# A change to a kernel

A Trainium2 kernel in raw Bass. Each change is traced through the code before it is run; then its result is given, and at the end why.

## The inputs

The reference program's inputs, by name, type and shape:

~~~text
L0_attn_a_hidden_states: float32 [2, 512, 512]
L0_attn_a_q_codes: int32 [512, 4096]
L0_attn_a_q_scales: float32 [4, 4096]
L0_attn_a_k_codes: int32 [512, 1024]
L0_attn_a_k_scales: float32 [4, 1024]
L0_attn_a_v_codes: int32 [512, 1024]
L0_attn_a_v_scales: float32 [4, 1024]
L0_attn_a_o_codes: int32 [4096, 512]
L0_attn_a_o_scales: float32 [32, 512]
L0_attn_b_Wq: float32 [512, 512]
L0_attn_b_Wk: float32 [512, 128]
L0_attn_b_Wv: float32 [512, 128]
L0_attn_b_Wo: float32 [512, 512]
L0_ffn_gate_w: float32 [8, 512]
L0_ffn_lora_A: float32 [8, 64, 512]
L0_ffn_lora_B: float32 [8, 512, 64]
~~~

## The kernel

This version passes the check below. Parts that the changes do not touch are left out, as marked.

~~~python
from contextlib import ExitStack
import numpy as np
import concourse.bass as bass
from concourse import mybir
F32 = mybir.dt.float32
F16 = mybir.dt.float16
BF16 = mybir.dt.bfloat16
I32 = mybir.dt.int32
U32 = mybir.dt.uint32
ALU = mybir.AluOpType
ACT = mybir.ActivationFunctionType
AX = mybir.AxisListType.X
P = 128
B, S, D = 2, 512, 512
TOK = B * S
NT = TOK // P
# ... lines 17 to 19 left out
A_HEADS, KV_HEADS, A_HD = 32, 8, 128
# ... lines 21 to 25 left out
X_UP = 2.0 ** 10
W_UP = 2.0 ** 10
PROJ_DN = 2.0 ** -18
PROJ_DN_B = 2.0 ** -15
P_UP = 2.0 ** 15
MASKED = -1e30
S_OFF = [0, P, 3 * P, 6 * P]
TRI = 10 * P
S_BANK = [(0, 0), (1, 0), (0, P), (2, 0)]
S_ORDER = (0, 2, 1, 3)
S_PLACE = {0: 0, 2: 1, 1: 2, 3: 3}
BANK_PLACES = ((0, 2), (2, 3), (3, 4))
P_BLOCKS = 20
P_STEP = 6
HI_AT = [15, 10, 5, 0]
LO_AT = [4, 3, 2, 1]
LO_STEP = 5
A_ORDER = (3, 0, 2, 1)
# ... lines 44 to 65 stand in the diff
HALF = NT // 2
GATE_BANK = [5, 7]
MT_BANK = [2, 0]
CTX_BANK = 5
B_PT_BANK = [[3, 4, 7], [3, 6, 7]]
LOTS = (("lora_a", "gate", "lora_b"), ("b_q", "b_kv", "b_o"))
WEIGHTS = LOTS[0] + LOTS[1]
W_COLS = {"lora_a": KT * EXPERTS * RANK, "lora_b": KT * D, "b_q": KT * D, "b_kv": KT * 2 * KV_HEADS * B_HD,
# ... lines 74 to 92 stand in the diff
    ctx = ExitStack()
    with ctx:
        def sb(name, shape, dt):
            return ctx.enter_context(nc.sbuf_tensor(name, shape, dt))
        def sem(name):
            return ctx.enter_context(nc.semaphore(name))
        bank = [ctx.enter_context(nc.psum_tensor(f"bank{i}", [P, 512], F32)) for i in range(8)]
        x = sb("x", [P, NT, D], F32)
        xt_hi = sb("xt_hi", [P, KT, TOK], F16)
        xt_lo = sb("xt_lo", [P, KT, TOK], F16)
        xn = sb("xn", [P, 2, D], F32)
        ident = sb("ident", [P, P], F32)
        ident_h = sb("ident_h", [P, P], F16)
        ident_b = sb("ident_b", [P, P], BF16)
        mask_f = sb("mask_f", [P, P], F32)
        mask_b = sb("mask_b", [P, P], BF16)
        cos_b = sb("cos_b", [P, ST, B_HD // 2], F32)
        sin_b = sb("sin_b", [P, ST, 2, B_HD // 2], F32)
# ... lines 111 to 166 left out
        rt2 = sa("rt2", [P, 2, S], F32)
# ... lines 168 to 176 left out
        raw = {"lora_a": qcode_f.rearrange("p g n -> p (g n)"), "lora_b": qscale[:].rearrange("p g n -> p (g n)"),
# ... lines 178 to 239 left out
        q_w, kv_w, o_w = sem("q_w"), sem("kv_w"), sem("o_w")
        proj_ps, proj_read, rot_ready, rothi_done, rot_done, vhi_done = (sem(n) for n in (
            "proj_ps", "proj_read", "rot_ready", "rothi_done", "rot_done", "vhi_done"))
# ... lines 243 to 245 left out
        ctx_ps, ctxhi_done, ctx_done, o_ps, o_added = (sem(n) for n in (
            "ctx_ps", "ctxhi_done", "ctx_done", "o_ps", "o_added"))
# ... lines 248 to 316 left out
        def _(pool):
# ... lines 318 to 335 left out
            def deq_kv(j, i, n):
                pool.wait_ge(kv_code, j + 1)
                pool.wait_ge(d_wscale["kv"], 32 * j + 32)
                flat = lambda a: a[:, i].rearrange("p g n -> p (g n)")
                dequant(n, flat(kvcode_f), flat(kvscale), flat(wkv_hi), flat(wkv_lo)).then_inc(kv_w, 1)
            def deq_q(j, h, n):
                pool.wait_ge(q_code, j + 1)
                pool.wait_ge(d_wscale["q"], 16 * j + 16)
                c = slice(h * P, (h + 1) * P)
                dequant(n, qcode_f[:, :, c], qscale[:, :, c], wq_hi[:, :, c], wq_lo[:, :, c]).then_inc(q_w, 1)
            def deq_o(j, half, g, n):
                pool.wait_ge(o_code, j + 1)
                pool.wait_ge(d_wscale["o"], 16 * j + 16)
                dequant(n, ocode_f[:, g], oscale[:, g], wo_hi[:, half, g], wo_lo[:, half, g]).then_inc(o_w, 1)
            def rope_add(j, name):
                u = ROT_OF[PROJ_AT[name]]
                pool.wait_ge(proj_read, 12 * j + PROJ_AT[name] + 1)
                pool.tensor_tensor(rt1[:, u % 2], rt1[:, u % 2], rt2[:, u % 2], ALU.add).then_inc(rot_ready, 1)
            def rope_lo(j, name):
                u = ROT_OF[PROJ_AT[name]]
                kind, i = name
                hi, lo = (k_hi, k_lo) if kind == "k" else (q_hi, q_lo)
                pool.wait_ge(rothi_done, 10 * j + u + 1)
# ... lines 359 to 399 stand in the diff
            ln_rsqrt(0, ST + 1)
            deq_q(0, 0, 1)
            ln_rsqrt(0, ST + 2)
# ... lines 403 to 408 stand in the diff
                group(2 * i + 2, 0, False)
            group(KV_HEADS - 1, 1, True)
            def largest(lot):
                c = slice(lot * 3, lot * 3 + 3)
                pool.wait_ge(amaxw_done[lot], 3)
                pool.partition_all_reduce(pow_w[:, c], amax_w[:, c], P, bass.bass_isa.ReduceOp.max
                                          ).then_inc(redw[lot], 1)
            def w_low(n, part, parts):
                pool.wait_ge(whi_done, WEIGHTS.index(n) + 1)
                w = W_COLS[n] // parts
                c = slice(part * w, (part + 1) * w)
                pool.tensor_tensor(w_lo[n][:, c], raw[n][:, c], w_hi[n][:, c], ALU.subtract).then_inc(wlo_done, 1)
            largest(0)
            for t in range(ST):
                ln_rsqrt(1, t)
            w_low("lora_a", 0, 1)
            w_low("gate", 0, 1)
# ... lines 426 to 442 left out
            w_low("lora_b", 0, 1)
# ... lines 444 to 490 left out
        def _(act):
# ... lines 492 to 511 left out
            def rope_hi(j, name):
                u = ROT_OF[PROJ_AT[name]]
                kind, i = name
                act.wait_ge(rot_ready, 10 * j + u + 1)
                act.activation((k_hi if kind == "k" else q_hi)[:, i], rt1[:, u % 2], ACT.Copy).then_inc(rothi_done, 1)
# ... lines 517 to 547 left out
            def probs_high(j, s, first=False):
                act.wait_ge(rden_done, 8 * j + s + 1)
                if not (first and s < 2):
                    act.wait_ge(d_turned[s % 2], 64 * j + 16 * (s // 2))
                for c, i in enumerate(A_ORDER):
                    act.activation(p_row[:, s % 2, HI_AT[i]:HI_AT[i] + P_STEP * i + 1:P_STEP], turned_back(i, s),
                                   ACT.Copy, scale=rden[:, s % 2, c:c + 1]).then_inc(phi_done, 1)
            def ctx_high(j, kind, s):
                act.wait_ge(ctx_ps, 8 * j + s + 1)
                act.activation(ctx_hi[:, s], bank[ring_bank(kind, s)][:], ACT.Copy, scale=1.0 / P_UP
                               ).then_inc(ctxhi_done, 1)
            def next_kv_q(j, last):
                act.wait_ge(kv_w, 2 * j + 2)
                act.wait_ge(q_w, 4 * j + 4)
                if last:
                    for n in LOTS[0]:
                        act.dma_start(raw[n], t_in[n]).then_inc(d_raw[0], 16)
                    return
                for n in ("q", "kv"):
                    load_codes(act, n, j + 1)
                    load_scales(act, n, j + 1)
            def next_o(j, last):
                act.wait_ge(o_w, 4 * j + 4)
                if last:
                    for n in LOTS[1]:
                        act.dma_start(raw[n], t_in[n]).then_inc(d_raw[1], 16)
                    return
# ... lines 575 to 626 stand in the diff
            group(KV_HEADS - 1, False, True)
            ctx_high(KV_HEADS - 1, "cc", 6)
            ctx_high(KV_HEADS - 1, "cc", 7)
            def w_scale(n):
                i = WEIGHTS.index(n)
                act.wait_ge(invw_done[i // 3], 1)
                act.activation(raw[n], raw[n], ACT.Copy, scale=inv_w[:, i:i + 1]).then_inc(w_scaled, 1)
            def w_high(n):
                act.wait_ge(w_scaled, WEIGHTS.index(n) + 1)
                act.activation(w_hi[n][:], raw[n], ACT.Copy).then_inc(whi_done, 1)
            for n in LOTS[0]:
                w_scale(n)
                w_high(n)
            beside = [(w, n) for n in LOTS[1] for w in (w_scale, w_high)]
            def m_high(m, src_scale):
                act.wait_ge(mt_ps, m + 1)
                act.activation(mt_hi[:, m % 2], bank[MT_BANK[m % 2]][:],
# ... lines 644 to 691 left out
            def k_out(t):
# ... lines 693 to 698 left out
                for e in range(2):
                    for f in range(2):
                        last = act.activation(
                            kt[f * h:(f + 1) * h, :, e, f, ts],
                            bank[t_bank(5 * t + 4)][e * h:(e + 1) * h].rearrange("p (c n) -> p c n", c=4), ACT.Copy)
                last.then_inc(bt_act, 1)
# ... lines 705 to 732 left out
        @block.tensor
        def _(pe):
            def three(out_ap, a_hi, a_lo, b_hi, b_lo, k, n, stop=True):
                pe.matmul(out_ap, a_hi, b_hi, start=(k == 0), stop=False)
                pe.matmul(out_ap, a_hi, b_lo, start=False, stop=False)
                return pe.matmul(out_ap, a_lo, b_hi, start=False, stop=(stop and k == n - 1))
            def ln_t(c, t):
                i = NT * c + t
                pe.wait_ge(xn_ready, i + 1)
                if i >= 2:
                    pe.wait_ge(xt_done, i - 1)
                for k in range(KT):
                    mm = pe.transpose(bank[LN_BANK[c][t % 2]][:, k * P:(k + 1) * P],
                                      xn[:, t % 2, k * P:(k + 1) * P], ident[:])
                mm.then_inc(xt_ps, 1)
            pe.wait_ge(d_const, 16 * N_CONST)
            for t in range(NT):
# ... lines 750 to 770 stand in the diff
                    pe.wait_ge(kv_w, 2 * j + 1)
# ... lines 772 to 779 stand in the diff
                        c0 = (b * ST + t) * P
                        for g in range(KT):
                            mm = three(o_ap[:, t * P:(t + 1) * P], xt_hi[:, g, c0:c0 + P], xt_lo[:, g, c0:c0 + P],
                                       wkv_hi[:, 1, g], wkv_lo[:, 1, g], g, KT)
                else:
                    for g in range(KT):
                        hd = slice(s % GROUP * P, (s % GROUP + 1) * P)
                        a_hi, a_lo = ((wkv_hi[:, 0, g], wkv_lo[:, 0, g]) if kind == "k" else
                                      (wq_hi[:, g, hd], wq_lo[:, g, hd]))
                        mm = three(o_ap[:], a_hi, a_lo, xt_hi[:, g, cols], xt_lo[:, g, cols], g, KT)
                mm.then_inc(proj_ps, 1)
            def scores(j, s, first):
                b = s // GROUP
                n = 8 * j + s
                if s == 0:
                    pe.wait_ge(rot_done, 10 * j + ROT_OF[PROJ_AT["k", 0]] + 1)
                if s == 4:
                    pe.wait_ge(rot_done, 10 * j + ROT_OF[PROJ_AT["k", 1]] + 1)
                pe.wait_ge(rot_done, 10 * j + ROT_OF[PROJ_AT["q", s]] + 1)
                for i in A_ORDER:
                    bk, o = a_bank(i, s)
                    w = (i + 1) * P
                    if i == 3 and not (first and s < 2):
                        pe.wait_ge(plo_done, 4 * (n - 2) + 1)
                    if i == 0 and not (first and s == 0):
                        pe.wait_ge(exp_done, 4 * (n - 1) + 3)
                    if i == 1 and not (first and s == 0):
                        pe.wait_ge(rsum_down, n)
                    o_ap = bank[bk][:, o:o + w]
                    qs = slice(i * P, (i + 1) * P)
                    pe.matmul(o_ap, q_hi[:, s, qs], k_hi[:, b, 0:w], start=True, stop=False)
                    pe.matmul(o_ap, q_hi[:, s, qs], k_lo[:, b, 0:w], start=False, stop=False)
                    pe.matmul(o_ap, q_lo[:, s, qs], k_hi[:, b, 0:w], start=False, stop=False)
# ... lines 813 to 823 stand in the diff
                    n = ST - kt
                    o_ap = o_bank[:, kt * P:S]
                    hi_at, lo_at = 15 - LO_STEP * kt, ST - kt
                    hi = p_turned[:, s % 2, hi_at:hi_at + n]
                    lo = p_turned[:, s % 2, lo_at:lo_at + LO_STEP * (n - 1) + 1:LO_STEP]
                    vs = slice(kt * P, (kt + 1) * P)
                    pe.matmul(o_ap, v_hi[:, b, vs], hi, start=(kt == 0), stop=False)
# ... lines 831 to 839 stand in the diff
                ts = slice((t % ST) * P, (t % ST + 1) * P)
                for hh in range(GROUP):
# ... lines 842 to 899 stand in the diff
                    pe.wait_ge(mt_done, m - 1)
                bk = bank[MT_BANK[m % 2]]
                for k in range(KT):
                    mm = pe.transpose(bk[:, k * P:(k + 1) * P], src[:, k * P:(k + 1) * P], ident[:])
                mm.then_inc(mt_ps, 1)
            def second(m, name):
                wh = w_hi[name][:].rearrange("p (k n) -> p k n", k=KT)
                wl = w_lo[name][:].rearrange("p (k n) -> p k n", k=KT)
                pe.wait_ge(mt_done, m + 1)
                if m >= 2:
                    pe.wait_ge(y_added, m - 1)
                for k in range(KT):
                    ks = slice(k * P, (k + 1) * P)
                    mm = three(bank[6 + m % 2][:], mt_hi[:, m % 2, ks], mt_lo[:, m % 2, ks], wh[:, k], wl[:, k], k, KT)
                mm.then_inc(y_ps, 1)
            def wide(out_ap, t, name, n):
                wh = w_hi[name][:].rearrange("p (k n) -> p k n", k=KT)
# ... lines 917 to 921 left out
            def experts(ph):
# ... lines 923 to 942 left out
                for t in range(NT):
                    if t + 1 < NT:
                        turn(m0 + t + 1, hs[:, (t + 1) % 2], hs_done, f0 + t + 2)
                    elif ph == 0:
                        ln_t(2, 0)
                        ln_t(2, 1)
                    second(m0 + t, "lora_b")
# ... lines 950 to 1013 left out
            def b_transposes(n, i, i2, first, awaited):
# ... lines 1015 to 1018 left out
                for kt in (0, 1, 3, 2):
                    if kt > i:
                        continue
# ... lines 1022 to 1043 left out
            def b_group(j, first):
                for s in range(1 if first else 0, 8):
# ... lines 1046 to 1051 left out
                    elif not first:
# ... lines 1053 to 1070 left out
        def _(dve):
# ... lines 1072 to 1126 left out
            def first_q(i):
# ... lines 1128 to 1133 left out
                dve.tensor_tensor(wq_lo[:, :, c], qcode_f[:, :, c], wq_hi[:, :, c], ALU.subtract).then_inc(q_w, 1)
# ... lines 1135 to 1144 left out
                if t + 2 < NT:
                    ln_stats(0, t + 2)
                ln_lo(0, t)
                if t == ST:
                    first_q(0)
                if t + 2 < NT:
                    ln_norm(0, t + 2)
            first_q(1)
            dve.tensor_tensor(c_score[:, 0:1], pow_q[:, 0:1], pow_q[:, 1:2], ALU.mult).then_inc(chain, 1)
            dve.tensor_tensor(c_out[:], pow_q[:, 2:3], pow_q[:, 3:4], ALU.mult).then_inc(chain, 1)
            dve.wait_ge(chain, 5)
            k_a = float(A_HD ** -0.5) / 16.0
            dve.tensor_scalar(c_score[:, 1:2], c_score[:, 0:1], -k_a, None, ALU.mult).then_inc(chain, 1)
            dve.tensor_scalar(c_out[:], c_out[:], 1.0 / (4.0 * W_UP), None, ALU.mult).then_inc(chain, 1)
            dve.wait_ge(chain, 7)
            dve.tensor_scalar(c_score[:, 0:1], c_score[:, 0:1], k_a, None, ALU.mult).then_inc(chain, 1)
            def rope(j, name):
                idx = PROJ_AT[name]
                u = ROT_OF[idx]
                dve.wait_ge(proj_ps, 12 * j + idx + 1)
                if u >= 2:
                    dve.wait_ge(rot_done, 10 * j + u - 1)
                h = P // 2
                ps = bank[ring_bank(*name)]
                dve.tensor_tensor(rt2[0:h, u % 2], ps[h:P], sin_a[h:P], ALU.mult)
                dve.tensor_tensor(rt2[h:P, u % 2], ps[0:h], sin_a[0:h], ALU.mult)
                dve.tensor_tensor(rt1[:, u % 2], ps[:], cos_a[:], ALU.mult).then_inc(proj_read, 1)
            def v_low(j, b):
                dve.wait_ge(vhi_done, 2 * j + b + 1)
                dve.scalar_tensor_tensor(out=v_lo[:, b], in0=bank[ring_bank("v", b)][:], scalar=PROJ_DN,
                                         in1=v_hi[:, b], op0=ALU.mult, op1=ALU.subtract).then_inc(proj_read, 1)
            def a_max(j, s):
                n = 8 * j + s
                for c, i in enumerate(A_ORDER):
                    bk, o = a_bank(i, s)
                    if i != 2:
                        dve.wait_ge(s_ps, 3 * n + {3: 1, 0: 2, 1: 3}[i])
                    dve.tensor_reduce(smax[:, s % 2, c:c + 1], bank[bk][:, o:o + (i + 1) * P], AX,
                                      ALU.max).then_inc(smax_done, 1)
            def row_max(n, i2, ps, own):
                for bk, (c0, c1) in enumerate(BANK_PLACES):
# ... lines 1186 to 1197 left out
            def row_factors(j, s):
                n = 8 * j + s
                dve.wait_ge(exp_done, 4 * n + 4)
                dve.tensor_scalar(rsum[:, s % 2], bank[3][:, SUMS_AT:SUMS_AT + ST], 1.0 / P_UP, None, ALU.mult
                                  ).then_inc(rsum_down, 1)
                dve.wait_ge(rsum_down, n + 1)
                dve.reciprocal(rden[:, s % 2], rsum[:, s % 2]).then_inc(rden_done, 1)
            def probs_low(j, s):
                n = 8 * j + s
                for c, i in enumerate(A_ORDER):
                    dve.wait_ge(phi_done, 4 * n + c + 1)
                    dve.scalar_tensor_tensor(out=p_row[:, s % 2, LO_AT[i]:LO_AT[i] + P_STEP * i + 1:P_STEP],
                                             in0=turned_back(i, s), scalar=rden[:, s % 2, c:c + 1],
                                             in1=p_row[:, s % 2, HI_AT[i]:HI_AT[i] + P_STEP * i + 1:P_STEP],
                                             op0=ALU.mult, op1=ALU.subtract).then_inc(plo_done, 1)
            def ctx_low(j, kind, s):
                dve.wait_ge(ctxhi_done, 8 * j + s + 1)
                dve.scalar_tensor_tensor(out=ctx_lo[:, s], in0=bank[ring_bank(kind, s)][:], scalar=1.0 / P_UP,
                                         in1=ctx_hi[:, s], op0=ALU.mult, op1=ALU.subtract).then_inc(ctx_done, 1)
            def o_add(j, kind, t, last=False):
                dve.wait_ge(o_ps, NT * j + t + 1)
                dve.scalar_tensor_tensor(out=x[:, t], in0=bank[ring_bank(kind, t)][:], scalar=c_out[:, 0:1],
                                         in1=x[:, t], op0=ALU.mult, op1=ALU.add).then_inc(o_added, 1)
                if last:
                    dve.wait_ge(o_added, NT * j + t + 1)
                    ln_stats(1, t)
            def w_largest(n):
                i = WEIGHTS.index(n)
                dve.wait_ge(d_raw[i // 3], 48)
                dve.tensor_reduce(amax_w[:, i:i + 1], raw[n], AX, ALU.max,
                                  apply_absolute_value=True).then_inc(amaxw_done[i // 3], 1)
            def w_factors(lot):
                power_of_two(pow_w, inv_w, slice(3 * lot, 3 * lot + 3), redw[lot], invw_done[lot])
                p = {n: pow_w[:, i:i + 1] for i, n in enumerate(WEIGHTS)}
                if lot == 0:
                    dve.tensor_tensor(c_ffn[:], p["lora_a"], p["lora_b"], ALU.mult).then_inc(chain, 1)
                    dve.tensor_scalar(c_gate[:], p["gate"], 1.0 / (X_UP * W_UP), None, ALU.mult).then_inc(chain, 1)
                    dve.wait_ge(chain, 10)
                    dve.tensor_scalar(c_ffn[:], c_ffn[:], 1.0 / (32.0 * W_UP), None, ALU.mult).then_inc(chain, 1)
                    return
                k_b = float(B_HD ** -0.5) / 1024.0
                dve.tensor_tensor(c_score_b[:, 0:1], p["b_q"], p["b_kv"], ALU.mult).then_inc(chain, 1)
                dve.tensor_tensor(c_out_b[:], p["b_kv"], p["b_o"], ALU.mult).then_inc(chain, 1)
                dve.wait_ge(chain, 13)
                dve.tensor_scalar(c_out_b[:], c_out_b[:], 1.0 / (32.0 * W_UP), None, ALU.mult).then_inc(chain, 1)
                dve.tensor_scalar(c_score_b[:, 1:2], c_score_b[:, 0:1], -k_b, None, ALU.mult).then_inc(chain, 1)
# ... lines 1244 to 1314 stand in the diff
            group(KV_HEADS - 1, False, True)
            ctx_low(KV_HEADS - 1, "cc", 6)
            ctx_low(KV_HEADS - 1, "cc", 7)
            for t in range(ST - 1, NT):
                if t == NT - 2:
                    ln_norm(1, 0)
                    ln_norm(1, 1)
                o_add(KV_HEADS - 1, "oo", t, True)
            steps = [0]
            def step(ins):
                ins.then_inc(gate_step, 1)
                steps[0] += 1
                dve.wait_ge(gate_step, steps[0])
            pair = [P, HALF, TOP_K]
            all_e = [P, HALF, TOP_K, EXPERTS]
            def gate_choice(ph, h):
                ts = slice(h * HALF, (h + 1) * HALF)
# ... lines 1332 to 1335 left out
                for t in tiles:
                    last = dve.max(top[:, t], lg[:, t])
                step(last)
                dve.tensor_tensor(dif[:, ts], top[:, ts, 0:TOP_K], top[:, ts, 0:1].broadcast_to(pair),
                                  ALU.subtract).then_inc(dif_done, 1)
                for t in tiles:
                    last = dve.max_index(topi[:, t], top[:, t], lg[:, t])
                step(last)
# ... lines 1344 to 1378 left out
            def experts(ph, after):
# ... lines 1380 to 1382 left out
                for t in range(NT):
# ... lines 1384 to 1387 left out
                    if ph == 0 and 1 <= t < 4:
                        w_largest(LOTS[1][t - 1])
# ... lines 1390 to 1475 left out
            def b_group(j, first):
                for s in range(8):
# ... lines 1478 to 1487 left out
                    elif not first:
# ... lines 1489 to 1492 left out
            last = 8 * KV_HEADS - 1
            b_low(last, 1, False)
            b_low_piece(last, 1, 1)
            for s in (6, 7):
                b_rden(last - 7 + s, s % 2, False)
# ... lines 1498 to 1523 left out
def kernel(**inputs):
# ... lines 1525 to 1537 left out
    lora_a, lora_b = a["L0_ffn_lora_A"], a["L0_ffn_lora_B"]
    arrays = {
# ... lines 1540 to 1545 left out
        "lora_b": tiles(lora_b.transpose(0, 2, 1).reshape(EXPERTS * RANK, D)),
# ... lines 1547 to 1553 left out
    t_in = {n[3:]: nc.dram_tensor(n, v.shape, mybir.dt.from_np(v.dtype), kind="ExternalInput").ap()
            for n, v in arrays.items()}
    out = nc.dram_tensor("out", (B, S, D), F32, kind="ExternalOutput").ap()
# ... lines 1557 to 1559 left out
~~~

## The check

Each version is built for the chip and then run in the instruction-level simulator with its race detector on. The run must end, and the outputs must be finite and agree with the reference within bounds. A version can fail by a data race, a semaphore race, a deadlock, NaN or inf, wrong values, a read of memory that it has not written, or a refusal by the build. The simulator fills memory that was never written with NaN and refuses most reads of bytes that still belong to an earlier tile.

## Change 1, to the kernel above

~~~diff
--- before.py
+++ after.py
@@ -44,22 +44,22 @@
 A_TILE = {3: 0, 0: 1, 2: 2, 1: 3}
 A_BANK = {0: (2, 0), 2: (2, P), 1: (3, 0)}
 SUMS_AT = 2 * P
-PROJ = [("k", 0), ("q", 0), ("q", 1), ("q", 2), ("q", 3), ("v", 0), ("k", 1), ("q", 4), ("q", 5), ("v", 1), ("q", 6),
+PROJ = [("k", 0), ("q", 0), ("q", 1), ("q", 2), ("q", 3), ("v", 0), ("k", 1), ("q", 4), ("q", 5), ("q", 6), ("v", 1),
         ("q", 7)]
 PROJ_AT = {name: i for i, name in enumerate(PROJ)}
 V_AT = [PROJ_AT["v", b] for b in range(B)]
 ROT_AT = [i for i, (n, _) in enumerate(PROJ) if n != "v"]
 ROT_OF = {idx: u for u, idx in enumerate(ROT_AT)}
 RING_BANKS = (4, 5, 6, 7)
-RING = [("k", 0), ("q", 0),
-        ("cc", 6), ("q", 1), ("q", 2), ("oo", 3),
-        ("cc", 7), ("q", 3), ("v", 0),
-        ("c", 0), ("k", 1), ("oo", 4),
-        ("c", 1), ("q", 4), ("oo", 5), ("oo", 6),
-        ("c", 2), ("q", 5), ("oo", 7), ("v", 1),
-        ("c", 3), ("q", 6), ("q", 7),
-        ("c", 4), ("o", 0), ("o", 1),
-        ("c", 5), ("o", 2)]
+AHEAD = [("k", 0), ("q", 0), ("q", 1)]
+RING = [("q", 2), ("cc", 6), ("oo", 3),
+        ("q", 3), ("cc", 7), ("v", 0),
+        ("k", 1), ("q", 4), ("c", 0), ("oo", 4),
+        ("q", 5), ("c", 1), ("oo", 5), ("oo", 6),
+        ("q", 6), ("c", 2), ("oo", 7), ("v", 1),
+        ("q", 7), ("c", 3), ("n", ("k", 0)),
+        ("n", ("q", 0)), ("c", 4), ("o", 0), ("o", 1),
+        ("n", ("q", 1)), ("c", 5), ("o", 2)]
 assert len(RING) == 28
 T_OFF = {0: 0, 1: S, 3: S + 3 * P, 2: 2 * S}
 LN_BANK = [(0, 1), (2, 3), (3, 4), (3, 4)]
@@ -74,19 +74,29 @@
           "b_o": KT * D, "gate": KT * EXPERTS}
 QUANT = ("q", "k", "v", "o")
 QUANT_COLS = {"q": P, "k": P // 4, "v": P // 4, "o": P}
+def ring_place(kind, k):
+    return RING.index(("n", (kind, k)) if (kind, k) in AHEAD else (kind, k))
 def ring_bank(kind, k):
-    return RING_BANKS[RING.index((kind, k)) % 4]
-def ring_holder(kind, k, first=False, tail=False):
-    i = RING.index((kind, k)) - 4
-    while True:
-        back = 1 if i < 0 else 0
-        if first and back:
-            return None
-        held = RING[i % 28]
-        if (first and held[0] in ("cc", "oo")) or (tail and not back and held[0] not in ("cc", "oo")):
-            i -= 4
-            continue
-        return held[0], held[1], back
+    return RING_BANKS[ring_place(kind, k) % 4]
+def ring_holder(kind, k, place):
+    i = ring_place(kind, k) - 4
+    while i >= -28:
+        held, back = RING[i % 28], i < 0
+        before = held[0] in ("cc", "oo")
+        if place == "start":
+            there = not back and held[0] == "n"
+        elif place == "first":
+            there = held[0] == "n" if back else not before
+        elif place == "last":
+            there = back or held[0] != "n"
+        elif place == "tail":
+            there = held[0] != "n" if back else before
+        else:
+            there = True
+        if there:
+            return held[0], held[1], int(back)
+        i -= 4
+    return None
 def t_bank(unit):
     return (2, 7)[unit % 2]
 def build(nc, t_in, out):
@@ -359,41 +369,48 @@
                 pool.tensor_tensor(lo[:, i], rt1[:, u % 2], hi[:, i], ALU.subtract).then_inc(rot_done, 1)
             def group(j, half, last):
                 n0 = 10 * j + FIRST
-                rope_add(j, ("k", 0))
-                rope_add(j, ("q", 0))
-                rope_lo(j, ("k", 0))
-                rope_lo(j, ("q", 0))
-                rope_add(j, ("q", 1))
+                rope_add(j, ("q", 2))
                 deq_o(j, half, 0, n0)
-                rope_lo(j, ("q", 1))
-                rope_add(j, ("q", 2))
-                deq_o(j, half, 1, n0 + 1)
                 rope_lo(j, ("q", 2))
                 rope_add(j, ("q", 3))
-                deq_o(j, half, 2, n0 + 2)
+                deq_o(j, half, 1, n0 + 1)
                 rope_lo(j, ("q", 3))
                 rope_add(j, ("k", 1))
-                deq_o(j, half, 3, n0 + 3)
+                deq_o(j, half, 2, n0 + 2)
                 rope_lo(j, ("k", 1))
                 rope_add(j, ("q", 4))
-                if not last:
-                    deq_kv(j + 1, 0, n0 + 4)
+                deq_o(j, half, 3, n0 + 3)
                 rope_lo(j, ("q", 4))
                 rope_add(j, ("q", 5))
                 if not last:
-                    deq_q(j + 1, 0, n0 + 5)
+                    deq_kv(j + 1, 0, n0 + 4)
                 rope_lo(j, ("q", 5))
                 rope_add(j, ("q", 6))
                 if not last:
-                    deq_q(j + 1, 1, n0 + 6)
+                    deq_q(j + 1, 0, n0 + 5)
                 rope_lo(j, ("q", 6))
                 rope_add(j, ("q", 7))
                 if not last:
-                    deq_q(j + 1, 2, n0 + 7)
+                    deq_q(j + 1, 1, n0 + 6)
                 rope_lo(j, ("q", 7))
-                if not last:
-                    deq_q(j + 1, 3, n0 + 8)
-                    deq_kv(j + 1, 1, n0 + 9)
+                if last:
+                    return
+                deq_q(j + 1, 2, n0 + 7)
+                rope_add(j + 1, ("k", 0))
+                rope_add(j + 1, ("q", 0))
+                rope_lo(j + 1, ("k", 0))
+                rope_lo(j + 1, ("q", 0))
+                deq_q(j + 1, 3, n0 + 8)
+                rope_add(j + 1, ("q", 1))
+                deq_kv(j + 1, 1, n0 + 9)
+                rope_lo(j + 1, ("q", 1))
+            def start():
+                rope_add(0, ("k", 0))
+                rope_add(0, ("q", 0))
+                rope_lo(0, ("k", 0))
+                rope_lo(0, ("q", 0))
+                rope_add(0, ("q", 1))
+                rope_lo(0, ("q", 1))
             FIRST = 4
             deq_kv(0, 0, 0)
             ln_rsqrt(0, ST)
@@ -403,6 +420,7 @@
             ln_rsqrt(0, ST + 3)
             deq_q(0, 1, 2)
             deq_kv(0, 1, 3)
+            start()
             group(0, 0, False)
             with pool.Fori(0, KV_HEADS // 2 - 1) as i:
                 group(2 * i + 1, 1, False)
@@ -575,52 +593,55 @@
                 load_codes(act, "o", j + 1)
                 load_scales(act, "o", j + 1)
             def group(j, first, last):
-                rope_hi(j, ("k", 0))
-                rope_hi(j, ("q", 0))
                 a_exps(j, 0)
                 if not first:
                     ctx_high(j - 1, "cc", 6)
                 probs_high(j, 0, first)
-                rope_hi(j, ("q", 1))
+                rope_hi(j, ("q", 2))
                 next_kv_q(j, last)
                 a_exps(j, 1)
                 if not first:
                     ctx_high(j - 1, "cc", 7)
-                rope_hi(j, ("q", 2))
                 probs_high(j, 1, first)
+                rope_hi(j, ("q", 3))
                 v_high(j, 0)
-                rope_hi(j, ("q", 3))
                 a_exps(j, 2)
+                probs_high(j, 2)
+                rope_hi(j, ("k", 1))
                 ctx_high(j, "c", 0)
-                probs_high(j, 2)
                 if not last:
                     codes(j, kvcode, kvcode_f, d_code["kv"], 32 * (j + 1) + 32, kv_code)
-                rope_hi(j, ("k", 1))
                 a_exps(j, 3)
+                rope_hi(j, ("q", 4))
                 ctx_high(j, "c", 1)
                 probs_high(j, 3)
-                rope_hi(j, ("q", 4))
+                rope_hi(j, ("q", 5))
                 if not last:
                     codes(j, qcode, qcode_f, d_code["q"], 16 * (j + 1) + 16, q_code)
-                next_o(j, last)
                 a_exps(j, 4)
                 ctx_high(j, "c", 2)
                 probs_high(j, 4)
+                rope_hi(j, ("q", 6))
+                next_o(j, last)
                 v_high(j, 1)
-                rope_hi(j, ("q", 5))
                 a_exps(j, 5)
                 ctx_high(j, "c", 3)
                 probs_high(j, 5)
-                rope_hi(j, ("q", 6))
+                rope_hi(j, ("q", 7))
                 a_exps(j, 6)
                 ctx_high(j, "c", 4)
                 probs_high(j, 6)
-                rope_hi(j, ("q", 7))
                 if not last:
+                    rope_hi(j + 1, ("k", 0))
+                    rope_hi(j + 1, ("q", 0))
                     codes(j, ocode, ocode_f, d_code["o"], 16 * (j + 1) + 16, o_code)
                 a_exps(j, 7)
                 ctx_high(j, "c", 5)
                 probs_high(j, 7)
+                if not last:
+                    rope_hi(j + 1, ("q", 1))
+            for name in AHEAD:
+                rope_hi(0, name)
             group(0, True, False)
             with act.Fori(1, KV_HEADS - 1) as j:
                 group(j, False, False)
@@ -750,21 +771,22 @@
                 ln_t(0, t)
             pe.wait_ge(chain, 3)
             pe.wait_ge(xt_done, ST)
-            def ring_wait(j, kind, k, first=False, tail=False):
-                held = ring_holder(kind, k, first, tail)
+            def ring_wait(j, kind, k, place):
+                held = ring_holder(kind, k, place)
                 if held is None:
                     return
                 name, i, back = held
-                group_of = j - back - (name in ("cc", "oo"))
                 if name in ("c", "cc"):
-                    pe.wait_ge(ctx_done, 8 * group_of + i + 1)
+                    pe.wait_ge(ctx_done, 8 * (j - back - (name == "cc")) + i + 1)
                 elif name in ("o", "oo"):
-                    pe.wait_ge(o_added, NT * group_of + i + 1)
+                    pe.wait_ge(o_added, NT * (j - back - (name == "oo")) + i + 1)
+                elif name == "n":
+                    pe.wait_ge(proj_read, 12 * (j - back + 1) + PROJ_AT[i] + 1)
                 else:
-                    pe.wait_ge(proj_read, 12 * group_of + PROJ_AT[name, i] + 1)
-            def project(j, kind, s, first):
+                    pe.wait_ge(proj_read, 12 * (j - back) + PROJ_AT[name, i] + 1)
+            def project(j, kind, s, place):
                 o_ap = bank[ring_bank(kind, s)]
-                ring_wait(j, kind, s, first)
+                ring_wait(-1 if place == "start" else j - ((kind, s) in AHEAD), kind, s, place)
                 b = s if kind != "q" else s // GROUP
                 cols = slice(b * S, (b + 1) * S)
                 if (kind, s) == ("k", 0):
@@ -772,8 +794,8 @@
                 if (kind, s) == ("v", 0):
                     pe.wait_ge(kv_w, 2 * j + 2)
                 if kind == "q" and b == 0:
-                    pe.wait_ge(q_w, 4 * j + (4 if first else s + 1))
-                if (kind, s) == ("q", 0) and first:
+                    pe.wait_ge(q_w, 4 * j + (4 if place == "start" else s + 1))
+                if (kind, s) == ("q", 0) and place == "start":
                     pe.wait_ge(xt_done, NT)
                 if kind == "v":
                     for t in range(ST):
@@ -813,11 +835,11 @@
                     mm = pe.matmul(bank[bk][:, o + w - P:o + w], ident_b[:], mask_b[:], start=False, stop=True)
                     if i != 0:
                         mm.then_inc(s_ps, 1)
-            def a_pv(j, kind, s, ring_j, first=False, tail=False):
+            def a_pv(j, kind, s, ring_j, place):
                 b = s // GROUP
                 if s % GROUP == 0:
                     pe.wait_ge(proj_read, 12 * j + V_AT[b] + 1)
-                ring_wait(ring_j, kind, s, first, tail)
+                ring_wait(ring_j, kind, s, place)
                 pe.wait_ge(d_turned[s % 2], 64 * j + 16 * (s // 2) + 16)
                 o_bank = bank[ring_bank(kind, s)]
                 for kt in range(ST):
@@ -831,9 +853,9 @@
                     pe.matmul(o_ap, v_hi[:, b, vs], lo, start=False, stop=False)
                     mm = pe.matmul(o_ap, v_lo[:, b, vs], hi, start=False, stop=(kt == ST - 1))
                 mm.then_inc(ctx_ps, 1)
-            def a_out(j, half, kind, t, ring_j, first=False, tail=False):
+            def a_out(j, half, kind, t, ring_j, place):
                 b = t // ST
-                ring_wait(ring_j, kind, t, first, tail)
+                ring_wait(ring_j, kind, t, place)
                 if t == 0:
                     pe.wait_ge(o_w, 4 * j + 4)
                 pe.wait_ge(ctx_done, 8 * j + GROUP * (b + 1))
@@ -842,58 +864,63 @@
                     mm = three(bank[ring_bank(kind, t)][:], ctx_hi[:, b * GROUP + hh, ts],
                                ctx_lo[:, b * GROUP + hh, ts], wo_hi[:, half, hh], wo_lo[:, half, hh], hh, GROUP)
                 mm.then_inc(o_ps, 1)
-            def group(j, half, first):
-                project(j, "k", 0, first)
-                project(j, "q", 0, first)
+            def group(j, half, place):
+                first, last = place == "first", place == "last"
                 scores(j, 0, first)
+                project(j, "q", 2, place)
                 if not first:
-                    a_pv(j - 1, "cc", 6, j)
-                project(j, "q", 1, first)
-                project(j, "q", 2, first)
+                    a_pv(j - 1, "cc", 6, j, place)
+                    a_out(j - 1, 1 - half, "oo", 3, j, place)
+                scores(j, 1, first)
+                project(j, "q", 3, place)
                 if not first:
-                    a_out(j - 1, 1 - half, "oo", 3, j)
-                scores(j, 1, first)
+                    a_pv(j - 1, "cc", 7, j, place)
+                project(j, "v", 0, place)
+                scores(j, 2, first)
+                project(j, "k", 1, place)
+                project(j, "q", 4, place)
+                a_pv(j, "c", 0, j, place)
                 if not first:
-                    a_pv(j - 1, "cc", 7, j)
-                project(j, "q", 3, first)
-                project(j, "v", 0, first)
-                scores(j, 2, first)
-                a_pv(j, "c", 0, j, first)
-                project(j, "k", 1, first)
+                    a_out(j - 1, 1 - half, "oo", 4, j, place)
+                scores(j, 3, first)
+                project(j, "q", 5, place)
+                a_pv(j, "c", 1, j, place)
                 if not first:
-                    a_out(j - 1, 1 - half, "oo", 4, j)
-                scores(j, 3, first)
-                a_pv(j, "c", 1, j, first)
-                project(j, "q", 4, first)
+                    a_out(j - 1, 1 - half, "oo", 5, j, place)
+                    a_out(j - 1, 1 - half, "oo", 6, j, place)
+                scores(j, 4, first)
+                project(j, "q", 6, place)
+                a_pv(j, "c", 2, j, place)
                 if not first:
-                    a_out(j - 1, 1 - half, "oo", 5, j)
-                    a_out(j - 1, 1 - half, "oo", 6, j)
-                scores(j, 4, first)
-                a_pv(j, "c", 2, j, first)
-                project(j, "q", 5, first)
-                if not first:
-                    a_out(j - 1, 1 - half, "oo", 7, j)
-                project(j, "v", 1, first)
+                    a_out(j - 1, 1 - half, "oo", 7, j, place)
+                project(j, "v", 1, place)
                 scores(j, 5, first)
-                a_pv(j, "c", 3, j, first)
-                project(j, "q", 6, first)
-                project(j, "q", 7, first)
+                project(j, "q", 7, place)
+                a_pv(j, "c", 3, j, place)
+                if not last:
+                    project(j + 1, "k", 0, place)
                 scores(j, 6, first)
-                a_pv(j, "c", 4, j, first)
-                a_out(j, half, "o", 0, j, first)
-                a_out(j, half, "o", 1, j, first)
+                if not last:
+                    project(j + 1, "q", 0, place)
+                a_pv(j, "c", 4, j, place)
+                a_out(j, half, "o", 0, j, place)
+                a_out(j, half, "o", 1, j, place)
                 scores(j, 7, first)
-                a_pv(j, "c", 5, j, first)
-                a_out(j, half, "o", 2, j, first)
-            group(0, 0, True)
+                if not last:
+                    project(j + 1, "q", 1, place)
+                a_pv(j, "c", 5, j, place)
+                a_out(j, half, "o", 2, j, place)
+            for kind, s in AHEAD:
+                project(0, kind, s, "start")
+            group(0, 0, "first")
             with pe.Fori(0, KV_HEADS // 2 - 1) as i:
-                group(2 * i + 1, 1, False)
-                group(2 * i + 2, 0, False)
-            group(KV_HEADS - 1, 1, False)
-            a_pv(KV_HEADS - 1, "cc", 6, KV_HEADS, tail=True)
-            a_pv(KV_HEADS - 1, "cc", 7, KV_HEADS, tail=True)
+                group(2 * i + 1, 1, "middle")
+                group(2 * i + 2, 0, "middle")
+            group(KV_HEADS - 1, 1, "last")
+            a_pv(KV_HEADS - 1, "cc", 6, KV_HEADS, "tail")
+            a_pv(KV_HEADS - 1, "cc", 7, KV_HEADS, "tail")
             for t in range(ST - 1, NT):
-                a_out(KV_HEADS - 1, 1, "oo", t, KV_HEADS, tail=True)
+                a_out(KV_HEADS - 1, 1, "oo", t, KV_HEADS, "tail")
             def turn(m, src, ready, count):
                 pe.wait_ge(ready, count)
                 if m >= 2:
@@ -1244,71 +1271,75 @@
                 dve.wait_ge(chain, 15)
                 dve.tensor_scalar(c_score_b[:, 0:1], c_score_b[:, 0:1], k_b, None, ALU.mult).then_inc(chain, 1)
             def group(j, first, last):
-                rope(j, ("k", 0))
-                rope(j, ("q", 0))
                 a_max(j, 0)
-                rope(j, ("q", 1))
+                rope(j, ("q", 2))
+                row_factors(j, 0)
+                probs_low(j, 0)
                 if not first:
                     ctx_low(j - 1, "cc", 6)
-                row_factors(j, 0)
-                probs_low(j, 0)
-                rope(j, ("q", 2))
+                a_max(j, 1)
                 if not first:
                     o_add(j - 1, "oo", 3)
-                a_max(j, 1)
-                if not first:
-                    ctx_low(j - 1, "cc", 7)
                 rope(j, ("q", 3))
                 row_factors(j, 1)
                 probs_low(j, 1)
+                if not first:
+                    ctx_low(j - 1, "cc", 7)
+                a_max(j, 2)
                 v_low(j, 0)
-                a_max(j, 2)
-                ctx_low(j, "c", 0)
                 rope(j, ("k", 1))
                 row_factors(j, 2)
                 probs_low(j, 2)
+                rope(j, ("q", 4))
+                ctx_low(j, "c", 0)
+                a_max(j, 3)
                 if not first:
                     o_add(j - 1, "oo", 4)
-                a_max(j, 3)
-                ctx_low(j, "c", 1)
-                rope(j, ("q", 4))
+                rope(j, ("q", 5))
                 row_factors(j, 3)
                 probs_low(j, 3)
-                if not first:
-                    o_add(j - 1, "oo", 5)
-                    o_add(j - 1, "oo", 6)
+                ctx_low(j, "c", 1)
                 if last:
                     w_largest("lora_a")
                     w_largest("gate")
                 a_max(j, 4)
-                ctx_low(j, "c", 2)
-                rope(j, ("q", 5))
+                if not first:
+                    o_add(j - 1, "oo", 5)
+                    o_add(j - 1, "oo", 6)
+                rope(j, ("q", 6))
                 row_factors(j, 4)
                 probs_low(j, 4)
+                ctx_low(j, "c", 2)
+                if last:
+                    w_largest("lora_b")
+                a_max(j, 5)
                 if not first:
                     o_add(j - 1, "oo", 7)
                 v_low(j, 1)
-                if last:
-                    w_largest("lora_b")
-                a_max(j, 5)
-                ctx_low(j, "c", 3)
-                rope(j, ("q", 6))
+                rope(j, ("q", 7))
                 row_factors(j, 5)
                 probs_low(j, 5)
-                rope(j, ("q", 7))
+                ctx_low(j, "c", 3)
                 a_max(j, 6)
-                ctx_low(j, "c", 4)
-                o_add(j, "o", 0, last)
+                if not last:
+                    rope(j + 1, ("k", 0))
+                    rope(j + 1, ("q", 0))
                 row_factors(j, 6)
                 probs_low(j, 6)
+                ctx_low(j, "c", 4)
+                a_max(j, 7)
+                o_add(j, "o", 0, last)
                 o_add(j, "o", 1, last)
-                a_max(j, 7)
-                ctx_low(j, "c", 5)
                 if last:
                     w_factors(0)
+                else:
+                    rope(j + 1, ("q", 1))
                 row_factors(j, 7)
                 probs_low(j, 7)
+                ctx_low(j, "c", 5)
                 o_add(j, "o", 2, last)
+            for name in AHEAD:
+                rope(0, name)
             group(0, True, False)
             with dve.Fori(1, KV_HEADS - 1) as j:
                 group(j, False, False)
~~~

### Trace

1. The hunks in order.
   - Constants: `PROJ` swaps `("v", 1)` and `("q", 6)`. `AHEAD` names k0, q0, q1. `RING` is reordered over banks 4 to 7, with `("n", ...)` entries for the next group's projections.
   - `ring_place`, `ring_bank`, `ring_holder`: a `place` string replaces the flags.
   - Pool `group` and `start`: RoPE adds and lows of the next group move to the end; the `deq_*` calls shift.
   - Act `group`: `rope_hi` of k0, q0, q1 of j+1 moves into group j; `next_o` moves.
   - PE `ring_wait`, `project`, `a_pv`, `a_out`, `group`: three projections run one group ahead.
   - DVE `group`: `rope(j + 1, ...)` for k0 and q0 after `a_max(j, 6)`, for q1 after `a_max(j, 7)`.

2. Counter orders. PROJ places are k0 0, q0 1, q1 2, q2 3, q3 4, v0 5, k1 6, q4 7, q5 8, q6 9, v1 10, q7 11. PE emits q2, q3, v0, k1, q4, q5, q6, v1, q7, then k0, q0, q1 of j+1. DVE's `proj_read` increments come in the same order. RoPE numbers u are k0 0, q0 1, q1 2, q2 3, q3 4, k1 5, q4 6, q5 7, q6 8, q7 9; Pool and Act follow that order. `ctx_done` (cc6, cc7, c0 to c5) and `o_added` also agree between PE, Act and DVE.

3. Ring places: q2 0, cc6 1, oo3 2, q3 3, cc7 4, v0 5, k1 6, q4 7, c0 8, oo4 9, q5 10, c1 11, oo5 12, oo6 13, q6 14, c2 15, oo7 16, v1 17, q7 18, c3 19, nk0 20, nq0 21, c4 22, o0 23, o1 24, nq1 25, c5 26, o2 27. PE's issue order matches. Does each holder cover the last user of its bank?
   - Start: k0 and q0 get None. q1 at 25 finds nq0 at 21, and with j = -1 waits for `proj_read` 2.
   - First: q2 goes back to nk0 and waits for 1; v0 skips cc6 and finds nq1, waiting for 3; k1 and q3 find None on unused banks 6 and 7.
   - Middle: q2 waits for o1 of j-1; cc6 for `proj_read` 12j+3; nk0 for `o_added` 8(j-1)+8 (oo7).
   - Last: o1 skips nk0 and waits for oo7.
   - Tail, j = 8: cc6 skips both n entries to v1, `proj_read` 84+11 = 95; cc7 waits for o1, 58; oo4 for cc6, `ctx_done` 63.
   
   Every bank reuse is covered by those waits.

4. Weights written early. Does `deq_q(j + 1, 0, ...)` overwrite head 0 while q4 still reads it? It follows `rope_add(j, ("q", 6))`, whose `proj_read` shows that q4's matmuls finished. Head 1 follows q7's read, so q5 is finished; heads 2 and 3 also follow it. The k half follows q5, past k1; the v half follows q7, past v1. `wo_hi[:, half]` is rewritten after q2 of group j, past oo7 of group j-1. `next_o` still waits `o_w, 4 * j + 4` ahead of its loads. These close.

5. Q and K buffers. `rope_hi(j + 1, ("k", 0))` overwrites `k_hi[:, 0]`, last read in `scores(j, 3)`. Its `rot_ready` descends from `proj_ps` of k0, emitted after `scores(j, 5)`; the Trainium skill's TensorE page has matmuls start and complete in program order. q0 and q1 follow scores 6 and 7. V half 1 is projected after cc6 and cc7. These close too.

6. Deadlock. At group end, DVE `rope(j + 1, ("q", 0))` needs PE's q0, whose wait is `pe.wait_ge(q_w, 4 * j + (4 if place == "start" else s + 1))`, i.e. 4(j+1)+1. Pool supplies it by `deq_q(j + 1, 0, ...)`, right after `rope_add` of q6. q1 needs count 4(j+1)+2, supplied before `rope_lo` of q7. Act's `codes` for q come after `rope_hi` of q5, early enough. For `next_kv_q(j)`, `deq_kv(j, 1)` needs only q1's read. No cycle shows.

7. Temporaries `rt1` and `rt2` have two slots, `u % 2`. The guard is unchanged: `if u >= 2: dve.wait_ge(rot_done, 10 * j + u - 1)`. For u = 0 and 1 there is no wait. In the old code, projection of k0 of group j followed `scores(j - 1, 7)` on PE, which waits for q7's `rot_done`, so all ten rotations of j-1 were finished. Those projections now lie ahead of scores 7. Is slot reuse still ordered?
   - k0 of j+1 uses slot 0, last held by q6 (u = 8). DVE runs `a_max(j, 6)` first; it waits for `s_ps` of scores 6, which waits for `rot_done` 10j+9. That is q6's `rope_lo`, so slot 0 is ordered.
   - q0 of j+1 uses slot 1, last held by q7 (u = 9), finished only at `rot_done` 10j+10.

8. Slot 1 with j = 0. DVE writes it for q7 (`proj_read` 12). Pool `rope_add(0, q7)` rewrites `rt1[:, 1]` reading `rt2[:, 1]`, Act `rope_hi(0, q7)` reads `rt1[:, 1]`, and Pool `rope_lo(0, q7)` reads it and raises `rot_done` to 10. DVE then runs row_factors 5, probs_low 5, ctx_low c3, a_max 6, rope k0, and rope q0, which writes `rt2[:, 1]` and `rt1[:, 1]`. Does any wait in between pass through q7's rotation?
   - `row_factors(0, 5)` and `probs_low(0, 5)` need Act's `a_exps(0, 5)` and `probs_high(0, 5)`, both issued ahead of `rope_hi(0, q7)`; so is `ctx_high(c, 3)`.
   - `a_max(0, 6)` needs scores 6: `rot_done` 9, `plo_done` of s = 4, `exp_done` of s = 5 and `rsum_down`. None reaches q7.
   - `proj_ps` 12+1 and 12+2: PE's k0 waits for `kv_w` 3 and its ring holder; q0 waits for `q_w` 5 and `proj_read` 11 (v1). Pool's `deq_kv(1, 0)` and `deq_q(1, 0)` both stand ahead of `rope_add(0, q7)`.
   - PE's c3 needs `d_turned` for s = 3, older still.
   
   Only scores 7 waits for `rot_done` 10, and PE issues it after q0's projection. DVE meets its result at `a_max(j, 7)`, after the write. Nothing orders the q0 write after Pool's add or the Act and Pool reads of q7. The pattern repeats in every group through j = 6.

9. q1 of j+1 (u = 2, slot 0) has an explicit wait for `rot_done` 10(j+1)+1, so it is safe. In the prologue k0 and q0 find fresh slots. The gap is confined to q0 of a next group.

10. Forecast. Ring holders, weights and counters hold up, and no hang appears. The fault is the unordered reuse of `rt1[:, 1]` and `rt2[:, 1]`: DVE's `rope(j + 1, ("q", 0))` against Pool's and Act's work on q7. The missing order exists on every schedule, first between groups 0 and 1, so the race detector should report it even if timing keeps the values right. The expected failure is a data race.

Verdict before the run: it fails with a data race (chance of passing: 7 in 100).

### Result

The version failed with a data race.

~~~text
RaceCondition: Single-core race (core 0)
WRITE(rt2) without proper synchronization with prior op READ(rt2) which is Pool instruction #68, but this WRITE is only synchronized with Pool instructions through #67.
Prior Instruction I-413 :  PL TensorTensor wait:S[proj_read]>=12 out=[dt.float32@rt1_set+512:[[1024, 128], [1, 512]]] in=[dt.float32@rt1_set+512:[[1024, 128], [1, 512]], dt.float32@rt2_set+512:[[1024, 128], [1, 512]]] op=AluOpType.add  update:S[rot_ready]++1
Current Instruction I-8446 : DVE TensorTensor wait:S[proj_ps]>=14 out=[dt.float32@rt2_set+512:[[1024, 64], [1, 512]]] in=[dt.float32@bank5_set+32768:[[512, 64], [1, 512]], dt.float32@sin_a_set+32768:[[512, 64], [1, 512]]] op=AluOpType.mult 
~~~

## Trying a fix

Step 8 found this: the write waiting `proj_ps` 14 is `rope(1, ("q", 0))` filling `rt2` slot 1, while Pool #68 is q7's add, waiting `proj_read` 12. The repair must supply `rot_done` 10j+10 before q0 alone; step 7 shows k0 ordered.

~~~diff
--- before.py
+++ after.py
@@ -1324,4 +1324,5 @@
                 if not last:
                     rope(j + 1, ("k", 0))
+                    dve.wait_ge(rot_done, 10 * j + 10)
                     rope(j + 1, ("q", 0))
                 row_factors(j, 6)
~~~

Count 10j+10 comes from q7's `rope_lo`, which follows Pool's add and Act's read, so both slot-1 temporaries are free. Only Pool raises `rot_done`, and later increments follow the counted ones. Deadlock is the new risk: Pool passes `deq_q(j + 1, 1, ...)` and Act reaches `rope_hi(j, ("q", 7))` without q0 or anything later on DVE, so no cycle appears. A second fault in left-out lines remains possible. Chance of passing: 88 in 100.

The patched version passed the check.

The pass bears out the forecast: the new wait orders q0's slot-1 writes after q7's `rope_lo`, and no deadlock or second fault showed; the patched version was not run on a chip. It cures the fault, and gives up the overlap of q0's rotation with the rest of q7's, holding `row_factors(j, 6)` behind it. The guard in `rope` is another place to mend.

## Why change 1 failed

The deciding rule is that a rotating slot whose last reader is on another engine may be rewritten only after a wait that covers that reader. It comes from the message and the code's waits. Before the change, PE projected k0 and q0 of the next group after `scores(j, 7)`, whose `rot_done` wait covers q7. The Trainium skill's Architecture page calls unsynced access by parallel engines a real hazard, so a chip could corrupt q7's rotation.

The trace in hindsight. The forecast was right. Step 8 decided it, with "Only scores 7 waits for `rot_done` 10".

Step 6 is false in "`deq_kv(j, 1)` needs only q1's read": it also waits for `kv_code` j + 1 and `d_wscale["kv"]` 32j + 32. Its finding of no cycle agrees with the patched version, which has the same order plus one `rot_done` wait before q0.

The result answers step 7's question for slot 1. The patched version's pass supports its finding on slot 0, and steps 3 to 5 on ring holders, weights and Q and K buffers, in the simulator.

To carry over. When a stage is moved ahead across a group boundary, check the first uses of each rotating slot whose guard skips them with a test such as `u >= 2`: find which wait protected them before the move, and whether one that covers the slot's last use still comes ahead of them.
